# A change to a kernel

A Trainium2 kernel in raw Bass. Each change is traced through the code before it is run; then its result is given, and at the end why.

## The inputs

From the reference program:

~~~python
kernel_name = 'mk_seq_postln_d1_jaxref_r8_7c0e26'
_drawn_inputs = setup_inputs
def setup_inputs(seed: int=0):
    np.random.seed(seed)
    _w = jnp.asarray
    def _L0_attn_setup():
        import jax, jax.numpy as jnp
        import numpy as np
        B, T, D = (1, 256, 512)
        H, G = (32, 8)
        HD = D // H
        REP = H // G
        KV_DIM = 2 * HD * G
        key = jax.random.key(seed)
        k0, k1, k2, k3 = jax.random.split(key, 4)
        x = jax.random.normal(k0, (B, T, D), dtype=jnp.float32)
        Wq = jax.random.normal(k1, (D, D), dtype=jnp.float32) * 0.02
        Wkv = jax.random.normal(k2, (D, KV_DIM), dtype=jnp.float32) * 0.02
        Wo = jax.random.normal(k3, (D, D), dtype=jnp.float32) * 0.02
        bo = jnp.zeros((D,), dtype=jnp.float32)
        return {'x': x, 'Wq': Wq, 'Wkv': Wkv, 'Wo': Wo, 'bo': bo}
    _L0_attn_in = _L0_attn_setup()
    def _L0_ffn_setup():
        import jax, jax.numpy as jnp
        import numpy as np
        B_, S, D_IN, D_OUT = (4, 256, 512, 512)
        N, RANK, ALPHA = (8, 16, 32)
        SCALE = ALPHA / RANK
        key = jax.random.key(seed)
        kx, ka, kb, kw, kbias = jax.random.split(key, 5)
        x = jax.random.normal(kx, (B_, S, D_IN), dtype=jnp.float32)
        lora_A = jax.random.normal(ka, (N, RANK, D_IN), dtype=jnp.float32) * (1.0 / np.sqrt(D_IN))
        lora_B = jax.random.normal(kb, (N, D_OUT, RANK), dtype=jnp.float32) * (1.0 / np.sqrt(RANK))
        W = jax.random.normal(kw, (D_OUT, D_IN), dtype=jnp.float32) * (1.0 / np.sqrt(D_IN))
        bias = jax.random.normal(kbias, (D_OUT,), dtype=jnp.float32) * 0.01
        lora_weights = jnp.full((N,), 1.0 / N, dtype=jnp.float32)
        return {'x': x, 'lora_A': lora_A, 'lora_B': lora_B, 'W': W, 'bias': bias, 'lora_weights': lora_weights}
    _L0_ffn_in = _L0_ffn_setup()
    _d = {'L0_attn_x': _L0_attn_in['x'], 'L0_attn_Wq': _L0_attn_in['Wq'], 'L0_attn_Wkv': _L0_attn_in['Wkv'], 'L0_attn_Wo': _L0_attn_in['Wo'], 'L0_attn_bo': _L0_attn_in['bo'], 'L0_ffn_lora_A': _L0_ffn_in['lora_A'], 'L0_ffn_lora_B': _L0_ffn_in['lora_B'], 'L0_ffn_W': _L0_ffn_in['W'], 'L0_ffn_bias': _L0_ffn_in['bias'], 'L0_ffn_lora_weights': _L0_ffn_in['lora_weights']}
    _x0 = _d['L0_attn_x']
    _d['L0_attn_x'] = jax.random.normal(jax.random.fold_in(jax.random.key(seed), 1), (1, 1024, 512), dtype=_x0.dtype)
    del _x0
    return _d
def setup_inputs(seed=0):
    import zlib
    import numpy as np
    out = dict(_drawn_inputs(seed))
    spreads = {'L0_attn_bo': (0.0, 0.1), 'L0_ffn_lora_weights': (0.125, 0.2)}
    factors = {'L0_attn_Wq': 8.0, 'L0_attn_Wkv': 3.362, 'L0_attn_Wo': 3.759, 'L0_ffn_bias': 8.0}
    for name, (base, spread) in spreads.items():
        noise = np.random.default_rng([zlib.crc32(name.encode()), seed]).standard_normal(out[name].shape)
        drawn = base * np.exp(spread * noise) if base else spread * noise
        out[name] = jnp.asarray(drawn.astype(out[name].dtype))
    for name, factor in factors.items():
        out[name] = (out[name] * factor).astype(out[name].dtype)
    return out
~~~

## The kernel

This version passes the check below. Parts that the changes do not touch are left out, as marked.

~~~python
import numpy as np
import concourse.bass as bass
from concourse import mybir
from contextlib import ExitStack
F32 = mybir.dt.float32
F32R = mybir.dt.float32r
BF16 = mybir.dt.bfloat16
ACT = mybir.ActivationFunctionType
ALU = mybir.AluOpType
AX = mybir.AxisListType.X
P = 128
LOWEST = -3.0e38
# ... lines 13 to 15 left out
def postln_kernel(nc, x, wq, wkv, wo, bo, lora_a, lora_b, w, bias, lora_w, xt, out):
    _, T, D = x.shape
    N_LORA, RANK, _ = lora_a.shape
    HD = 16
    H = D // HD
    G = wkv.shape[2] // HD
    REP = H // G
    NC = D // P
    NT = T // P
    HT = T // 2
    TB = HT // P
    KD = G * HD
    HC = P // HD
# ... lines 29 to 31 left out
    NPART = 3
    ROWS = 6 * HD
    NROW = ROWS + NPART
    NU = 2 * G
    CYCLES = [(u, s, p) for u in range(NU) for s in range(2) for p in range(2 * (u // G) + s + 1)]
    FIRST = [CYCLES.index((u, 0, 0)) for u in range(NU)]
    NCYC = len(CYCLES)
    LEAD = 3
    SLOTS = 5
    NP_BUF = 3
    def half_of(u):
        return u // G
    HQ = HT // 2
# ... lines 45 to 61 left out
    CHUNKS = []
    for u in range(NU):
        for qb in range(TB):
# ... lines 65 to 67 left out
    UNIT_CHUNKS = [sum(1 for ch in CHUNKS if ch[0] < u) for u in range(NU + 1)]
    def chunk_cost(ch):
        _, qb, own, heads = ch
# ... lines 71 to 74 left out
    for ch in CHUNKS:
        COST.append(COST[-1] + chunk_cost(ch))
    def rows_cycle(u):
        return (FIRST[u] - (LEAD if u > 1 else 2)) if u else -1
    ROWS_AT = {rows_cycle(u): u for u in range(1, NU)}
# ... lines 80 to 91 stand in the diff
    BLOCK_CYCLES = 2 * (2 + 1 + 4)
    BY_ACT = ("V", "VT")
    PROJ = [j for j in JOBS if j[0] in ("K", "Q")]
    PROJ_A = sum(1 for j in JOBS[:NJOB_A] if j in PROJ)
    def chunks_of_job(n, part):
        before, due = PLAN_A[n - 1][1] if n else 0, PLAN_A[n][1]
        a, b = (before + (max(before, due) - before) * p // 3 for p in (part, part + 1))
        return range(a, b)
    def nth(job, kinds):
        return sum(1 for j in JOBS[:JOB[job] + 1] if j[0] in kinds)
# ... lines 102 to 108 stand in the diff
        FILL[FIRST[G] + BLOCK_CYCLES * b + at] = job
    assert len(FILL) == len(LATER + STEPS) and max(FILL) < NCYC - 2 and not set(FILL) & set(ROWS_AT)
# ... lines 111 to 130 stand in the diff
    def dve_time(c):
        return DVE_FILL[FILL[c - 1][0]] if c - 1 in FILL else 0
    def level(chunks, cycles):
        total = COST[chunks[-1] + 1] - COST[chunks[0]]
# ... lines 135 to 158 left out
    PV_BANK, MISC = 6, 7
    def place_banks():
# ... lines 161 to 181 left out
        for cyc in range(NCYC):
            if cyc > until:
                held = None
            for j, lot in enumerate(chunks_of_cycle(cyc)):
                for n in lot:
                    take_chunk(n, [bank for bank in oldest if bank != held][0])
                if cyc in FILL and j == (0 if FILL[cyc][0] in LONG else 1):
                    held, until = take_misc(FILL[cyc], cyc)
# ... lines 190 to 196 stand in the diff
            ("T2", 3), ("WO", 2), ("T3", 0), ("WO", 3), ("T3", 1), ("FF", 0), ("T3", 2), ("FF", 1), ("T3", 3),
            ("FF", 2), ("FF", 3)]
    TAIL_ACT = [("T2", 0), ("T2", 1), ("T2", 2), ("N1", 0), ("T2", 3), ("N1", 1), ("T3", 0), ("N1", 2), ("T3", 1),
                ("N1", 3), ("T3", 2), ("N2", 0), ("T3", 3), ("N2", 1), ("N2", 2)]
# ... lines 201 to 207 left out
    def tail_bank(kind, i, k=0):
# ... lines 209 to 212 left out
    with ctx:
        def sb(name, shape, dt=F32):
            return ctx.enter_context(nc.sbuf_tensor(name, shape, dt))
        def sem(name):
            return ctx.enter_context(nc.semaphore(name))
# ... lines 218 to 222 left out
        XT = sb("XT", [P, 2, NC, T], F32R)
        WE = XT[:, 0, :, 0:D]
        WEL = XT[:, 1, :, 0:D]
        CT = XT[:, :, :, D:D + 2 * P].rearrange("p a c (b t) -> p b a c t", b=2)
        X1T = XT[:, :, :, D + 2 * P:D + 4 * P].rearrange("p a c (b t) -> p b a c t", b=2)
        WQ = sb("WQ", [P, 2, NC, D + 2 * KD], F32R)
        QS = sb("QS", [P, SLOTS, REP, HT], BF16)
        KS = sb("KS", [P, G, T], BF16)
        VX = sb("VX", [P, NT, G, 2 * HD])
        PB = sb("PB", [P, NP_BUF, REP, HT])
        parts = sb("parts", [P, 2, NPART, HT], BF16)
        bias_bc = sb("bias_bc", [P, D])
        ident = sb("ident", [P, P])
        ident_bf = sb("ident_bf", [P, P], BF16)
        mask = sb("mask", [P, HT], BF16)
# ... lines 238 to 243 stand in the diff
        NM2 = sb("NM2", [P, 2, TB, REP])
        NMP = sb("NMP", [P, 2, TB, NPART, REP], BF16)
        NMR = sb("NMR", [P, 2, HT], BF16)
        stats = sb("stats", [P, 4, 6])
# ... lines 248 to 264 left out
        norm_order = [(kind, b) for c, (kind, b, _) in FILL.items() if kind in ("WO", "FF")]
        norm_order += [(kind, B0 + i) for kind, i in TAIL if kind in ("WO", "FF")]
        NORM = {job: n for n, job in enumerate(norm_order)}
        PS = ctx.enter_context(nc.psum_tensor("PS", [P, 8, 512], F32))
        scr_q = nc.dram_tensor("scr_q", (2, NC, NPART, P, HT), BF16).ap()
# ... lines 270 to 276 stand in the diff
        wk_in, wq_in, ab_in, w_in, wo_in, bo_in = (sem(n) for n in (
            "wk_in", "wq_in", "ab_in", "w_in", "wo_in", "bo_in"))
        wq_rest_in, wv_in = sem("wq_rest_in"), sem("wv_in")
        consts = sem("consts")
# ... lines 281 to 287 left out
        wq_high, wq_split = sem("wq_high"), sem("wq_split")
        b_scaled = sem("b_scaled")
        wo_high, wo_split = sem("wo_high"), sem("wo_split")
# ... lines 291 to 297 stand in the diff
        max_read = sem("max_read")
        nm_ready = sem("nm_ready")
        nm_parts = sem("nm_parts")
        nm_turned = sem("nm_turned")
        nm_rows = sem("nm_rows")
        nm_in = sem("nm_in")
# ... lines 304 to 321 left out
        def freed(job):
            kind, b, _ = job
            if kind == "rows":
                return nm_rows, b + 1
            if kind in ("T1a", "T1b"):
                return ctx_ready, 2 * b + (2 if kind == "T1b" else 1)
            if kind in ("T2", "WO", "T3", "FF"):
                return {"T2": ct_ready, "WO": y1_read, "T3": x1t_ready, "FF": y2_read}[kind], b + 1
            if kind in BY_ACT:
                return v_read, nth(job, BY_ACT)
            return job_freed, nth(job, DVE_KINDS)
# ... lines 333 to 342 stand in the diff
            return wq_raw[:, :, k * P:(k + 1) * P]
        x_v = x.rearrange("a (h b p) d -> (a h) p b d", h=2, p=P)
        out_v = out.rearrange("a (b p) d -> (a b) p d", p=P)
        block = ctx.enter_context(nc.Block())
        @block.sync
        def _(sp):
            def load_turned(h):
                half = slice(h * HT, (h + 1) * HT)
                for c in range(NC):
                    sp.dma_start(XR[:, c, half], xt[c * P:(c + 1) * P, half]).then_inc(x_in[h][c], 16)
# ... lines 353 to 358 left out
            def parts_to_dram(n):
                kind, h, c = PROJ[n]
                sp.wait_ge(parts_ready, n + 1)
# ... lines 362 to 366 left out
            def load_keys(h, groups, landed):
                parts_landed(PROJ.index(("K", h, 0)))
                src = scr_k[h].rearrange("a (d g) t -> a d g t", g=G)[:, :, groups, :]
                for k, a in enumerate((0, 0, 0, 1, 1, 2)):
                    sp.dma_start(KS[k * HD:(k + 1) * HD, groups, h * HT:(h + 1) * HT], src[a]).then_inc(landed, 16)
            def load_queries(u):
                h, g = divmod(u, G)
                slot = u % SLOTS
                c, j0 = divmod(g * REP, HC)
                if u >= SLOTS:
                    sp.wait_ge(scores, SCORE_BANKS[FIRST[u - SLOTS + 1]])
                parts_landed(PROJ.index(("Q", h, c)))
                row = 0
                for run in (3, 2, 1):
                    sp.dma_start(QS[row:row + run * HD, slot, :, :],
                                 scr_q[h, c, 0:run].rearrange("a (d j) t -> (a d) j t", j=HC)[:, j0:j0 + REP, :])\
                        .then_inc(qs_in[slot], 16)
                    row += run * HD
            def move_maxima(u):
                sp.wait_ge(nm_rows, u + 1)
                for a in range(NPART):
                    sp.dma_start(QS[ROWS + a:ROWS + a + 1, u % SLOTS, :, :], NMR[a * REP:(a + 1) * REP, u % 2, :])\
                        .then_inc(nm_in, 16)
# ... lines 390 to 410 stand in the diff
                if cyc in WO_AT:
                    c = slice(2 * WO_AT.index(cyc), 2 * WO_AT.index(cyc) + 2)
                    sp.dma_start(wo_raw[:, c, :], wo.rearrange("(c p) n -> p c n", p=P)[:, c, :]).then_inc(wo_in, 16)
                if cyc == LORA_AT:
# ... lines 415 to 419 left out
                if cyc in X_AT:
                    for c in range(2 * NC):
                        sp.wait_ge(*x_split(c // NC, c % NC))
                    for b in range(2 * X_AT.index(cyc), 2 * X_AT.index(cyc) + 2):
                        sp.dma_start(X[:, b, :], x_v[b // TB][:, b % TB, :]).then_inc(x_back, 16)
                if cyc in W_AT:
                    sp.wait_ge(wq_split, NC)
# ... lines 427 to 441 left out
        def _(pool):
            step = [0]
            def link(ins):
                step[0] += 1
                ins.then_inc(pool_step, 1)
                pool.wait_ge(pool_step, step[0])
            def constant(ins, n):
                ins.then_inc(consts, 1)
                pool.wait_ge(consts, n)
            def low_part(n):
                pool.wait_ge(rest_split, n + 1)
                s = n % 2
                nc.gpsimd.tensor_tensor(parts[:, s, 2, :], rest[:, s, :], parts[:, s, 1, :], ALU.subtract)\
                    .then_inc(parts_ready, 1)
# ... lines 456 to 467 left out
                                        ALU.subtract).then_inc(wq_split, 1)
            def x_low_half(h, c):
                half = slice(h * HT, (h + 1) * HT)
# ... lines 471 to 476 stand in the diff
            nc.gpsimd.tensor_tensor(WQ[:, 1, :, D + KD:D + 2 * KD], wv_raw,
                                    WQ[:, 0, :, D + KD:D + 2 * KD].bitcast(F32), ALU.subtract).then_inc(wv_split, 1)
# ... lines 479 to 487 stand in the diff
                nc.gpsimd.tensor_tensor(WEL[:, c, :], w_raw[:, c, :], WE[:, c, :].bitcast(F32), ALU.subtract)\
                    .then_inc(we_split, 1)
            def residual_input(b):
# ... lines 491 to 496 left out
                nc.gpsimd.tensor_tensor(WQ[:, 1, c, 0:D], wo_raw[:, c, :], WQ[:, 0, c, 0:D].bitcast(F32),
                                        ALU.subtract).then_inc(wo_split, 1)
            def split_maxima(u):
# ... lines 500 to 506 stand in the diff
                link(nc.gpsimd.tensor_copy(NMP[:, par, :, 1, :], NM2[:, par, :, :]))
                nc.gpsimd.tensor_tensor(NMP[:, par, :, 2, :], NM2[:, par, :, :], NMP[:, par, :, 1, :],
                                        ALU.subtract).then_inc(nm_parts, 1)
# ... lines 510 to 549 left out
        def _(act):
            def act_job(n):
                kind, h, c = JOBS[n]
                if kind == "WE":
                    act.wait_ge(*freed(JOBS[n]))
                    nc.scalar.activation(WE[:, c, :], w_raw[:, c, :], ACT.Copy).then_inc(we_high, 1)
                    return
                act.wait_ge(job_done, n + 1)
                if kind == "V":
                    nc.scalar.activation(vT, job_bank(n), ACT.Copy).then_inc(v_read, 1)
                elif kind == "VT":
                    nc.scalar.activation(VX[:, h * TB:(h + 1) * TB, :, 0:HD],
                                         job_bank(n).rearrange("p (b g d) -> p b g d", b=TB, d=HD), ACT.Copy)\
                        .then_inc(v_read, 1)
                else:
# ... lines 565 to 581 stand in the diff
                    act.wait_ge(we_split, NC)
                if u >= G + 4:
                    act.wait_ge(wo_split, NC)
                cols = slice(s * HQ, (s + 1) * HQ)
                nc.scalar.activation(RAW[:, u, cols], PS[:, PV_BANK, cols], ACT.Copy).then_inc(raw_out, 1)
            def context_high(b, bank):
# ... lines 588 to 590 left out
                nc.scalar.activation(CT[:, b % 2, 0, :, :], blocks(PS[:, bank, :]), ACT.Copy).then_inc(ct_hi, 1)
            def x1_high(b, bank):
# ... lines 593 to 595 left out
                nc.scalar.activation(X1T[:, b % 2, 0, :, :], blocks(PS[:, bank, :]), ACT.Copy).then_inc(x1_hi, 1)
            def scaled(result, n, ready):
                s = slice(n % 4, n % 4 + 1)
                act.wait_ge(ln_root, n + 1)
                nc.scalar.activation(result, Y(n), ACT.Identity, bias=shift[:, s], scale=rstd[:, s])                    .then_inc(ready, 1)
# ... lines 601 to 609 left out
            def wq_high_half(k):
                act.wait_ge(wq_rest_in if k else wq_in, 16)
                nc.scalar.activation(wq_part(0, k), wq_part_raw(k), ACT.Copy).then_inc(wq_high, 1)
            def wo_high_half(c):
                act.wait_ge(wo_in, 32)
                act.wait_ge(job_done, JOB[("Q", 1, NC - 1)] + 1)
                nc.scalar.activation(WQ[:, 0, c, 0:D], wo_raw[:, c, :], ACT.Copy).then_inc(wo_high, 1)
            def x_high_half(h, c):
                half = slice(h * HT, (h + 1) * HT)
                act.wait_ge(x_in[h][c], 16)
                nc.scalar.activation(XT[:, 0, c, half], XR[:, c, half], ACT.Copy).then_inc(x_high, 1)
            act.wait_ge(wk_in, 16)
            nc.scalar.activation(WQ[:, 0, :, D:D + KD], wk_raw, ACT.Copy).then_inc(wk_high, 1)
            for c in range(NC):
                x_high_half(0, c)
# ... lines 625 to 643 stand in the diff
                if cyc - 2 in LAST_OF:
                    evacuate(*LAST_OF[cyc - 2])
                for k in range(len(pieces(cyc))):
                    e = SCORE_BANKS[cyc] + k
                    act.wait_ge(scores, e + 1)
                    nc.scalar.activation(PB[:, cyc % NP_BUF, k, :], PS[:, score_bank(e), :], ACT.Exp, scale=SCALE)\
                        .then_inc(probs, 1)
                    kind, b, _ = FILL.get(cyc - 2, ("", 0, 0))
                    if k == 0 and kind == "WO":
                        first_norm(b)
# ... lines 654 to 660 stand in the diff
                if FILL.get(cyc - 1) in PROJ:
                    middle_part(PROJ.index(FILL[cyc - 1]))
                if kind == "T2":
                    context_high(b, MISC_BANK[job])
# ... lines 665 to 681 left out
        def _(dve):
            step = [0]
            def link(ins):
                step[0] += 1
                ins.then_inc(dve_step, 1)
                dve.wait_ge(dve_step, step[0])
            def chunk_max(n):
                u, qb, own, heads = CHUNKS[n]
# ... lines 690 to 693 left out
                if not own:
                    nc.vector.tensor_reduce(part[:, j0:j1, 0:1], bank, AX, ALU.max).then_inc(max_read, 1)
# ... lines 696 to 698 left out
                if n >= 2:
                    dve.wait_ge(max_read, n - 1)
                for j in heads:
                    last = nc.vector.tensor_tensor_reduce(
# ... lines 703 to 705 left out
                last.then_inc(max_read, 1)
                if n + 1 == UNIT_CHUNKS[u + 1]:
                    finish_maxima(u)
            def finish_maxima(u):
                par = u % 2
                dve.wait_ge(max_read, UNIT_CHUNKS[u + 1])
                if u >= 2:
                    dve.wait_ge(nm_parts, u - 1)
# ... lines 714 to 722 left out
                nc.vector.tensor_tensor(NMP[:, par, :, 2, :], NM2[:, par, :, :], NMP[:, par, :, 1, :],
                                        ALU.subtract).then_inc(nm_parts, 1)
            def dve_job(n):
# ... lines 726 to 732 left out
                else:
                    dve.wait_ge(act_copied, nth(JOBS[n], HIGH_KINDS))
                if kind in ("K", "Q"):
# ... lines 736 to 739 left out
                    if m < 2:
                        dve.wait_ge(rest_split, m + 1)
                        dve.wait_ge(*freed(JOBS[n]))
                        nc.vector.tensor_tensor(parts[:, s, 2, :], rest[:, s, :], parts[:, s, 1, :], ALU.subtract)\
                            .then_inc(parts_ready, 1)
                else:
                    nc.vector.tensor_tensor(w_raw[:, c, :], bank, w_raw[:, c, :], ALU.add).then_inc(job_freed, 1)
            def normalise_context(b, k, bank):
# ... lines 748 to 753 left out
                nc.vector.tensor_tensor(CTX[b % 2][:, k * D // 2:(k + 1) * D // 2].rearrange("p (h d) -> p h d", d=HD),
                                        heads[:, :, 0:HD], rec[:, n % 4, :].unsqueeze(2)
                                        .broadcast_to([P, H // 2, HD]), ALU.mult).then_inc(ctx_ready, 1)
# ... lines 757 to 765 left out
            def y_free(n):
                m = n - 1 if n < 2 * TB else n - 4
                if m >= 0 and (n < 2 * TB or m >= 2 * TB):
                    dve.wait_ge(x1_ready, sum(1 for kind, _ in norm_order[:m + 1] if kind == "WO"))
                    dve.wait_ge(out_ready, sum(1 for kind, _ in norm_order[:m + 1] if kind == "FF"))
            def moments(n):
                s = n % 4
                for read, count in zip((y1_read, y2_read), residuals):
                    if count:
                        dve.wait_ge(read, count)
# ... lines 776 to 786 left out
            def first_residual(b, bank):
# ... lines 788 to 791 left out
                nc.vector.tensor_tensor(Y(n), PS[:, bank, :], X[:, b, :], ALU.add).then_inc(y1_read, 1)
                residuals[0] += 1
            def second_residual(b, bank):
# ... lines 795 to 798 left out
                nc.vector.tensor_tensor(Y(n), PS[:, bank, :], X1B[b % 2], ALU.add).then_inc(y2_read, 1)
                residuals[1] += 1
            def x_low_half(h, c):
                half = slice(h * HT, (h + 1) * HT)
                dve.wait_ge(x_high, h * NC + c + 1)
                nc.vector.tensor_tensor(XT[:, 1, c, half], XR[:, c, half], XT[:, 0, c, half].bitcast(F32),
                                        ALU.subtract).then_inc(x_split(h, c)[0], 1)
            nc.vector.memset(Z[:, :], 0.0).then_inc(zeros, 1)
            dve.wait_ge(wk_high, 1)
            nc.vector.tensor_tensor(WQ[:, 1, :, D:D + KD], wk_raw, WQ[:, 0, :, D:D + KD].bitcast(F32), ALU.subtract)\
                .then_inc(wk_split, 1)
            for c in range(NC):
                x_low_half(0, c)
# ... lines 812 to 828 stand in the diff
                    normalise_context(b, int(kind == "T1b"), MISC_BANK[job])
                if kind == "WO":
                    first_residual(b, MISC_BANK[job])
                if kind == "FF":
# ... lines 833 to 859 left out
        def _(pe):
            def was_read(user):
                if user in FREED_BY_JOB:
                    pe.wait_ge(*freed(user))
                elif user is not None:
                    pe.wait_ge(max_read, user + 1)
            def chunk_scores(n):
# ... lines 867 to 876 stand in the diff
                width = (qb + 1) * P if own else HT
                k0 = h * HT if own else 0
                was_read(CHUNK_BEHIND[n])
                for k, j in enumerate(heads):
                    last = nc.tensor.matmul(PS[:, CHUNK_BANK[n], k * width:(k + 1) * width],
                                            QS[0:ROWS, u % SLOTS, j, qb * P:(qb + 1) * P],
                                            KS[0:ROWS, g, k0:k0 + width], start=True, stop=True)
                last.then_inc(max_scores, 1)
            def turn_maxima(u):
                was_read(MISC_BEHIND["rows", u, 0])
                pe.wait_ge(nm_parts, u + 1)
                for qb in range(TB):
                    last = nc.tensor.matmul(PS[0:NPART * REP, MISC_BANK["rows", u, 0], qb * P:(qb + 1) * P],
# ... lines 890 to 895 stand in the diff
                terms = [(c, a, b) for c in range(NC) for a, b in ((0, 0), (0, 1), (1, 0))]
                for k in share(part, parts, len(terms)):
                    c, a, b = terms[k]
                    if ready is not None and (a, b) == (0, 0):
                        pe.wait_ge(*ready(c))
                    last = nc.tensor.matmul(bank, lhs(a, c), rhs(b, c), start=(k == 0), stop=(k == len(terms) - 1))
                return last
            def pe_job(n, part, parts=3):
# ... lines 904 to 906 left out
                if part == 0:
                    if n >= NJOB_A:
                        was_read(MISC_BEHIND[JOBS[n]])
                    elif n >= RING:
                        pe.wait_ge(*freed(JOBS[n - RING]))
                if kind in ("K", "V", "Q"):
                    if part == 0:
                        pe.wait_ge(*{"K": (wk_split, 1), "V": (wv_split, 1), "Q": (wq_split, c + 1)}[kind])
# ... lines 915 to 918 left out
                    last = halves(bank, lambda a, cc: WQ[:, a, cc, col:col + P],
                                  lambda a, cc: XT[:, a, cc, half], part, parts,
                                  (lambda cc: x_split(h, cc)) if kind == "K" else None)
                elif kind == "VT":
                    if part == 0:
                        pe.wait_ge(*freed(("V", h, 0)))
                    for b in share(part, parts, TB):
                        last = nc.tensor.transpose(bank[:, b * P:(b + 1) * P], vT[:, b * P:(b + 1) * P], ident[:, :])
                elif kind == "WE":
                    if part == parts - 1:
                        pe.wait_ge(b_scaled, 1)
                        last = nc.tensor.matmul(bank, a_raw[:, c * P:(c + 1) * P], bT, start=True, stop=True)
                if part == parts - 1:
                    last.then_inc(job_done, 1)
            def pe_step(kind, b, bank, part, parts=3):
                h, qb = divmod(b, TB)
                bank = PS[:, bank, :]
                if kind in ("T1a", "T1b"):
                    g0 = 4 * int(kind == "T1b")
                    if part == 0:
                        pe.wait_ge(raw_out, 2 * (h * G + g0 + 3) + qb // 2 + 1)
                    for g in share(part, parts, 4):
                        last = nc.tensor.transpose(bank[:, g * P:(g + 1) * P],
                                                   RAW[:, h * G + g0 + g, qb * P:(qb + 1) * P], ident[:, :])
                    done = t1_done
                elif kind in ("T2", "T3"):
                    if part == 0:
                        pe.wait_ge(*((ctx_ready, 2 * b + 2) if kind == "T2" else (x1_ready, b + 1)))
                    src = (CTX if kind == "T2" else X1)[b % 2]
                    for c in share(part, parts, NC):
                        last = nc.tensor.transpose(bank[:, c * P:(c + 1) * P], src[:, c * P:(c + 1) * P],
                                                   ident[:, :])
                    done = t2_done if kind == "T2" else t3_done
                elif kind == "WO":
                    if part == 0:
                        pe.wait_ge(ct_ready, b + 1)
                        pe.wait_ge(wo_split, NC)
                    last = halves(bank, lambda a, c: CT[:, b % 2, a, c, :], lambda a, c: WQ[:, a, c, 0:D],
                                  part, parts)
                    done = wo_done
                else:
                    if part == 0:
                        pe.wait_ge(x1t_ready, b + 1)
                        pe.wait_ge(we_split, NC)
                    last = halves(bank, lambda a, c: X1T[:, b % 2, a, c, :],
                                  lambda a, c: (WEL if a else WE)[:, c, :], part, parts)
                    done = ffn_done
                if part == parts - 1:
                    last.then_inc(done, 1)
            def run_idle(count):
                for _ in range(count):
                    nc.tensor.matmul(PS[:, MISC, :], Z[:, 0:P], Z[:, :], start=True, stop=True)
            pe.wait_ge(zeros, 1)
            run_idle(9)
            pe.wait_ge(consts, 1)
            for n in range(NJOB_A):
                for part in range(3):
# ... lines 976 to 985 stand in the diff
                if cyc not in FILL:
                    return
                kind, b, _ = job = FILL[cyc]
                long = kind in LONG
                if not long and head % 2 == 0:
                    return
                part, parts = (head, REP) if long else (head // 2, 2)
# ... lines 993 to 998 left out
            def accumulate(cyc):
# ... lines 1000 to 1003 left out
                if cyc == 0:
                    pe.wait_ge(*freed(FIRST_BEHIND[PV_BANK]))
                if p == 0 and u + s:
                    pe.wait_ge(raw_out, 2 * u + s)
                for k, (i, heads, skip) in enumerate(pieces(cyc)):
                    width = HQ - skip
                    for n, j in enumerate(heads):
                        last = nc.tensor.matmul(PS[32 * j:32 * j + 32, PV_BANK, s * HQ + skip:(s + 1) * HQ],
# ... lines 1012 to 1014 left out
                last.then_inc(pv_done, 1)
            def piece_scores(cyc, k):
# ... lines 1017 to 1020 left out
                if e < ST_BANKS:
                    pe.wait_ge(*freed(FIRST_BEHIND[score_bank(e)]))
                elif WIDE <= e < WIDE + MAX_BANKS:
                    pe.wait_ge(max_read, len(CHUNKS))
# ... lines 1025 to 1028 left out
                elif e >= ST_BANKS:
                    pe.wait_ge(probs, e - ST_BANKS + 1)
                nc.tensor.matmul(PS[:, score_bank(e), :], KS[0:NROW, u % G, kb * P:(kb + 1) * P],
                                 QS[0:NROW, u % SLOTS, heads[0]:heads[-1] + 1, s * HQ + skip:(s + 1) * HQ],
# ... lines 1033 to 1042 stand in the diff
                    if j < len(pieces(cyc)):
                        piece_scores(cyc, j)
                    filler(cyc, j)
                if cyc:
# ... lines 1047 to 1049 left out
            pe.wait_ge(max_read, len(CHUNKS))
            pe.wait_ge(probs, SCORE_BANKS[NCYC - 1])
            pe.wait_ge(*freed(MISC_ORDER[-1]))
            for n, (kind, i) in enumerate(TAIL):
# ... lines 1054 to 1064 left out
                if kind in ("T2", "T3") and i >= 2:
                    pe.wait_ge(*freed((kind, b - 2, 0)))
                if kind == "T3" and i < 2:
                    pe.wait_ge(*freed(("T2", b + 2, 0)))
                if kind == "WO" and i >= 2:
                    pe.wait_ge(*freed((kind, b - 2, 0)))
# ... lines 1071 to 1077 left out
def kernel(**inputs):
# ... lines 1079 to 1094 left out
    for name in _INS:
        a = _np.ascontiguousarray(laid[name])
        arrays[f"in_{name}_dram"] = a
        args.append(nc.dram_tensor(f"in_{name}_dram", a.shape, _mybir.dt.from_np(a.dtype), kind="ExternalInput").ap())
    for i, (shape, dtype) in enumerate(_OUTS):
        dt = _mybir.dt.from_np(_np.dtype(dtype))
        args.append(nc.dram_tensor(f"out_{i}_dram", shape, dt, kind="ExternalOutput").ap())
# ... lines 1102 to 1105 left out
~~~

## The check

Each version is built for the chip and then run in the instruction-level simulator with its race detector on. The run must end, and the outputs must be finite and agree with the reference within bounds. A version can fail by a data race, a semaphore race, a deadlock, NaN or inf, wrong values, a read of memory that it has not written, or a refusal by the build. The simulator fills memory that was never written with NaN and refuses most reads of bytes that still belong to an earlier tile.

## Change 1, to the kernel above

~~~diff
--- before.py
+++ after.py
@@ -80,12 +80,12 @@
     SCORE_BANKS = [0]
     for c in range(NCYC):
         SCORE_BANKS.append(SCORE_BANKS[-1] + len(pieces(c)))
-    PLAN_A = [(("K", 0, 0), 0), (("Q", 0, 0), 0), (("V", 0, 0), 0), (("Q", 0, 1), 0), (("VT", 0, 0), 0)]
-    PLAN_A += [(("Q", 0, 2), 2), (("K", 1, 0), 7), (("V", 1, 0), 11), (("Q", 0, 3), 14), (("VT", 1, 0), 16)]
+    PLAN_A = [(("K", 0, 0), 0), (("Q", 0, 0), 0), (("V", 0, 0), 0), (("Q", 0, 1), 4), (("VT", 0, 0), 5),
+              (("Q", 0, 2), 12), (("K", 1, 0), 16)]
     JOBS = [job for job, _ in PLAN_A]
     NJOB_A = len(JOBS)
-    ROWS0_AFTER = JOBS.index(("V", 1, 0))
-    LATER = [("Q", 1, c) for c in range(NC)] + [("WE", 0, c) for c in range(NC)]
+    LATER = [("Q", 0, 3), ("V", 1, 0), ("Q", 1, 0), ("VT", 1, 0), ("Q", 1, 1), ("WE", 0, 0), ("Q", 1, 2),
+             ("WE", 0, 1), ("Q", 1, 3), ("WE", 0, 2), ("WE", 0, 3)]
     JOBS += LATER
     JOB = {job: n for n, job in enumerate(JOBS)}
     RING = 4
@@ -102,7 +102,7 @@
     DVE_KINDS = ("K", "Q", "WE")
     HIGH_KINDS = ("K", "Q")
     STEPS = [(kind, b, 0) for b in range(TB) for kind in ("T1a", "T1b", "T2", "WO", "T3", "FF")]
-    FILL = dict(zip((2, 5, 8, 11, 13, 14, 16, 17), LATER))
+    FILL = dict(zip((2, 4, 5, 7, 8, 10, 11, 13, 14, 16, 17), LATER))
     for n, job in enumerate(STEPS):
         b, k = divmod(n, 6)
         at = ((0, 2, 5, 7, 10, 13) if b < TB - 1 else (0, 1, 3, 6, 9, 11))[k]
@@ -111,20 +111,20 @@
     assert list(FILL) == sorted(FILL)
     POOL_AT = {c + 1: [("low", PROJ.index(job))] for c, job in FILL.items() if job in PROJ}
     for b in range(TB):
-        POOL_AT.setdefault((22, 23, 24, 25)[b], []).append(("x", b))
-        POOL_AT.setdefault(3 * b + 14, []).append(("wo", b))
-        POOL_AT.setdefault((26, 29, 30, 31)[b], []).append(("x", TB + b))
+        POOL_AT.setdefault((19, 22, 24, 25)[b], []).append(("x", b))
+        POOL_AT.setdefault((16, 19, 22, 24)[b], []).append(("wo", b))
+        POOL_AT.setdefault((29, 29, 31, 32)[b], []).append(("x", TB + b))
         c = [c for c, job in FILL.items() if job == ("WO", b, 0)][0] + 2
         while on_diagonal(c):
             c += 1
         POOL_AT.setdefault(c, []).append(("bias", b))
-    WO_AT, LORA_AT, W_AT, SCALE_AT, X_AT = (1, 2), 4, (5, 7), 10, (8, 10, 13, 16)
+    WO_AT, LORA_AT, W_AT, SCALE_AT, X_AT = (1, 2), 3, (5, 7), 8, (8, 10, 13, 16)
     for c, job in FILL.items():
         if job[0] == "WE":
             POOL_AT.setdefault(c + 3, []).append(("we", job[2]))
-    WO_HIGH_AT = [3 * c + 13 for c in range(NC)]
-    PE_FILL = {"T1a": 520, "T1b": 520, "T2": 520, "T3": 520, "WE": 480}
-    DVE_FILL = {"T1a": 700, "T1b": 700, "T2": 600, "T3": 600, "WE": 700, "Q": 950, "WO": 1850, "FF": 1850}
+    WO_HIGH_AT = [15, 18, 21, 23]
+    PE_FILL = {"T1a": 520, "T1b": 520, "T2": 520, "T3": 520, "WE": 480, "VT": 300}
+    DVE_FILL = {"T1a": 700, "T1b": 700, "T2": 600, "T3": 600, "WE": 700, "Q": 950, "V": 0, "VT": 0, "WO": 1850, "FF": 1850}
     def pe_time(c):
         kind = FILL[c][0] if c in FILL else None
         return HT * len(pieces(c)) * (1 + 1.1) / 2.4 + (PE_FILL.get(kind, 2600) if kind else 0)
@@ -190,7 +190,8 @@
             if cyc in ROWS_AT:
                 held, until = take_misc(("rows", ROWS_AT[cyc], 0), cyc)
         return chunk_bank, chunk_behind, misc_bank, misc_behind
-    LONG = ("Q", "WO", "FF")
+    LONG = ("Q", "V", "WO", "FF")
+    DIRECT_BANKS = (0, 1, MISC, 2)
     CHUNK_BANK, CHUNK_BEHIND, MISC_BANK, MISC_BEHIND = place_banks()
     B0 = TB
     TAIL = [("T1", 0), ("T1", 1), ("T2", 0), ("T2", 1), ("T1", 2), ("WO", 0), ("T1", 3), ("T2", 2), ("WO", 1),
@@ -238,6 +239,9 @@
         Z = sb("Z", [P, HT], BF16)
         scrap = sb("scrap", [P, 2, HT], BF16)
         coef = sb("coef", [P, 1])
+        SEL = PB[:, NP_BUF - 1, :, :].rearrange("p j t -> p (j t)")[:, 0:(REP + 1) * NPART * ROWS // 2]
+        SELS = SEL.bitcast(BF16).rearrange("p (j a r) -> p j a r", j=REP + 1, a=NPART)
+        SEL_Q, SEL_K = SELS[:, 0:REP, :, :], SELS[:, REP, :, :]
         XR = X[:, :, :].rearrange("p b d -> p (b d)").rearrange("p (c t) -> p c t", c=NC)
         MX = sb("MX", [P, 2, TB, REP, 2])
         NM = sb("NM", [P, 2, TB, REP])
@@ -270,7 +274,7 @@
         scr_k = nc.dram_tensor("scr_k", (2, NPART, KD, HT), BF16).ap()
         zeros = sem("zeros")
         x_high = sem("x_high")
-        x_low = [sem(f"x_low{n}") for n in ("0", "1_dve", "1_pool")]
+        x_low = [sem(f"x_low{h}") for h in range(2)]
         x_back = sem("x_back")
         we_high, we_split = sem("we_high"), sem("we_split")
         x_in = [[sem(f"x_in{h}{c}") for c in range(NC)] for h in range(2)]
@@ -291,7 +295,10 @@
         rest_split = sem("rest_split")
         parts_ready = sem("parts_ready")
         parts_out = [sem(f"parts_out{b}") for b in range(2)]
-        ks_first = sem("ks_first")
+        sel_ready = sem("sel_ready")
+        moved = sem("moved")
+        moved_act, moved_dve = sem("moved_act"), sem("moved_dve")
+        first_row, odd_rows = sem("first_row"), sem("odd_rows")
         ks_in = [sem(f"ks_in{h}") for h in range(2)]
         qs_in = [sem(f"qs_in{s}") for s in range(SLOTS)]
         max_scores = sem("max_scores")
@@ -333,10 +340,12 @@
         MISC_ORDER = [("rows", 0, 0)] + [FILL[c] if c in FILL else ("rows", ROWS_AT[c], 0)
                                          for c in range(NCYC) if c in FILL or c in ROWS_AT]
         FREED_BY_JOB = set(MISC_ORDER)
+        def rows_turned(u):
+            return REP + u
         def blocks(bank):
             return bank.rearrange("p (c t) -> p c t", c=NC)
         def x_split(h, c):
-            return (x_low[0], c + 1) if h == 0 else (x_low[1 + c // 2], c % 2 + 1)
+            return x_low[h], c + 1
         def wq_part(half, k):
             return WQ[:, half, :, k * P:(k + 1) * P]
         def wq_part_raw(k):
@@ -390,21 +399,16 @@
             def store(b):
                 sp.wait_ge(out_ready, b + 1)
                 sp.dma_start(out_v[b], OUT[b % 2]).then_inc(out_done[b % 2], 16)
+            load_turned(1)
             for n in range(PROJ_A):
-                if JOB[PROJ[n]] == ROWS0_AFTER + 1:
-                    move_maxima(0)
                 parts_to_dram(n)
-                if n == 0:
-                    load_turned(1)
                 if n == 1:
-                    load_keys(0, slice(0, 2), ks_first)
-                    load_queries(0)
                     load_queries(1)
-                    load_keys(0, slice(2, G), ks_in[0])
-                if n == 3:
+                    load_keys(0, slice(1, G), ks_in[0])
+                if n == 2:
                     load_queries(2)
                     load_queries(3)
-                if n == 4:
+                if n == 3:
                     load_queries(4)
             load_keys(1, slice(0, G), ks_in[1])
             for cyc, (u, s, p) in enumerate(CYCLES):
@@ -471,6 +475,16 @@
                 pool.wait_ge(x_high, h * NC + c + 1)
                 nc.gpsimd.tensor_tensor(XT[:, 1, c, half], XR[:, c, half], XT[:, 0, c, half].bitcast(F32),
                                         ALU.subtract).then_inc(x_split(h, c)[0], 1)
+            heads_of = ident_bf[:, :].rearrange("p (d j) -> p j d", j=HC)[:, 0:REP, :]
+            keys_of = ident_bf[:, :].rearrange("p (d g) -> p g d", g=G)[:, 0, :]
+            link(nc.gpsimd.memset(SEL, 0.0))
+            for a, runs in enumerate(((0, 1, 2), (3, 4), (5,))):
+                for k in runs:
+                    nc.gpsimd.tensor_copy(SEL_K[:, a, k * HD:(k + 1) * HD], keys_of).then_inc(sel_ready, 1)
+            for a, runs in enumerate(((0, 3, 5), (1, 4), (2,))):
+                for k in runs:
+                    nc.gpsimd.tensor_copy(SEL_Q[:, :, a, k * HD:(k + 1) * HD], heads_of).then_inc(sel_ready, 1)
+            pool.wait_ge(sel_ready, 12)
             constant(nc.gpsimd.memset(KS[ROWS:NROW, :, :].rearrange("p g t -> p (g t)").bitcast(F32), ONE_ONE), 5)
             constant(nc.gpsimd.memset(VX[:, :, :, HD:2 * HD], 1.0), 6)
             pool.wait_ge(wv_high, 1)
@@ -479,9 +493,11 @@
             wq_low(1)
             wq_low(2)
             wq_low(3)
-            x_low_half(1, 2)
-            x_low_half(1, 3)
-            for n in range(2, PROJ_A):
+            for c in range(NC):
+                x_low_half(1, c)
+                if c == 1:
+                    low_part(2)
+            for n in range(3, PROJ_A):
                 low_part(n)
             def split_w(c):
                 pool.wait_ge(we_high, c + 1)
@@ -500,7 +516,7 @@
                 par = u % 2
                 pool.wait_ge(nm_ready, u + 1)
                 if u >= 2:
-                    pool.wait_ge(nm_turned, u - 1)
+                    pool.wait_ge(nm_turned, rows_turned(u - 2))
                 link(nc.gpsimd.tensor_copy(NMP[:, par, :, 0, :], NM[:, par, :, :]))
                 link(nc.gpsimd.tensor_tensor(NM2[:, par, :, :], NM[:, par, :, :], NMP[:, par, :, 0, :],
                                              ALU.subtract))
@@ -565,17 +581,29 @@
                     m = PROJ.index((kind, h, c))
                     if m >= 2:
                         act.wait_ge(parts_out[m % 2], 16 * (m // 2))
+                    if m in (2, 3):
+                        act.wait_ge(moved, 1 + REP * (m - 2))
                     nc.scalar.activation(parts[:, m % 2, 0, :], job_bank(n), ACT.Copy).then_inc(act_copied, 1)
             def middle_part(n):
                 act.wait_ge(*freed(PROJ[n]))
                 nc.scalar.activation(parts[:, n % 2, 1, :], rest[:, n % 2, :], ACT.Copy).then_inc(rest_split, 1)
             def turn_rows(u):
-                act.wait_ge(nm_turned, u + 1)
-                if u >= 2:
-                    act.wait_ge(nm_in, 16 * NPART * (u - 1))
+                act.wait_ge(nm_turned, rows_turned(u))
+                if u >= 3:
+                    act.wait_ge(nm_in, 16 * NPART * (u - 2))
                 nc.scalar.activation(NMR[0:NPART * REP, u % 2, :], PS[0:NPART * REP, MISC_BANK["rows", u, 0], :],
                                      ACT.Copy)\
                     .then_inc(nm_rows, 1)
+            def direct_keys():
+                act.wait_ge(moved, 1)
+                nc.scalar.activation(KS[0:ROWS, 0, 0:HT], PS[0:ROWS, MISC, :], ACT.Copy).then_inc(moved_act, 1)
+            def direct_queries(j):
+                act.wait_ge(moved, 2 + j)
+                nc.scalar.activation(QS[0:ROWS, 0, j, :], PS[0:ROWS, DIRECT_BANKS[j], :], ACT.Copy).then_inc(moved_act, 1)
+            def direct_rows(j, ready):
+                act.wait_ge(nm_turned, j + 1)
+                nc.scalar.activation(QS[ROWS:NROW, 0, j, :], PS[ROWS:NROW, DIRECT_BANKS[j], :], ACT.Copy)\
+                    .then_inc(ready, 1)
             def evacuate(u, s):
                 act.wait_ge(pv_done, last_of(u, s) + 1)
                 if u >= G:
@@ -625,19 +653,29 @@
             wq_high_half(0)
             act.wait_ge(wv_in, 16)
             nc.scalar.activation(WQ[:, 0, :, D + KD:D + 2 * KD], wv_raw, ACT.Copy).then_inc(wv_high, 1)
-            for n in range(NJOB_A):
-                act_job(n)
-                if JOBS[n] in PROJ:
-                    middle_part(PROJ.index(JOBS[n]))
-                if n == 0:
-                    wq_high_half(1)
-                    wq_high_half(2)
-                if n == 1:
-                    wq_high_half(3)
-                    for c in range(NC):
-                        x_high_half(1, c)
-                if n == ROWS0_AFTER:
-                    turn_rows(0)
+            act_job(JOB["K", 0, 0])
+            middle_part(0)
+            wq_high_half(1)
+            act_job(JOB["Q", 0, 0])
+            middle_part(1)
+            direct_keys()
+            wq_high_half(2)
+            wq_high_half(3)
+            for j in (0, 2):
+                direct_queries(j)
+            act_job(JOB["V", 0, 0])
+            for c in range(NC):
+                x_high_half(1, c)
+                if c == 1:
+                    act_job(JOB["Q", 0, 1])
+                    middle_part(2)
+            act_job(JOB["VT", 0, 0])
+            act_job(JOB["Q", 0, 2])
+            middle_part(3)
+            act_job(JOB["K", 1, 0])
+            middle_part(4)
+            direct_rows(0, first_row)
+            direct_rows(2, nm_rows)
             for cyc in range(NCYC):
                 if cyc >= NP_BUF:
                     act.wait_ge(pv_done, cyc - NP_BUF + 1)
@@ -654,7 +692,7 @@
                     if k == (0 if cyc < NCYC - 1 else len(pieces(cyc)) - 1) and kind == "FF":
                         second_norm(b)
                 kind, b, _ = job = FILL.get(cyc, ("", 0, 0))
-                if job in PROJ:
+                if job in PROJ or kind in BY_ACT:
                     act_job(JOB[job])
                 if FILL.get(cyc - 2, ("",))[0] == "WE":
                     act_job(JOB[FILL[cyc - 2]])
@@ -812,17 +850,20 @@
             dve.wait_ge(wq_high, 1)
             nc.vector.tensor_tensor(wq_part(1, 0), wq_part_raw(0), wq_part(0, 0).bitcast(F32), ALU.subtract)\
                 .then_inc(wq_split, 1)
+            dve.wait_ge(consts, 3)
             for n in range(NJOB_A):
                 for part in range(3):
                     if part == 2:
                         dve_job(n)
                     for k in chunks_of_job(n, part):
-                        if k == 0:
-                            dve.wait_ge(consts, 3)
                         chunk_max(k)
-                if n == 1:
-                    x_low_half(1, 0)
-                    x_low_half(1, 1)
+                if JOBS[n] == ("V", 0, 0):
+                    for j in (1, 3):
+                        dve.wait_ge(moved, 2 + j)
+                        nc.vector.tensor_copy(QS[0:ROWS, 0, j, :], PS[0:ROWS, DIRECT_BANKS[j], :]).then_inc(moved_dve, 1)
+            for j in (1, 3):
+                dve.wait_ge(nm_turned, j + 1)
+                nc.vector.tensor_copy(QS[ROWS:NROW, 0, j, :], PS[ROWS:NROW, DIRECT_BANKS[j], :]).then_inc(odd_rows, 1)
             for cyc in range(NCYC):
                 kind, b, _ = job = FILL.get(cyc - 1, ("", 0, 0))
                 if kind in ("T1a", "T1b"):
@@ -867,10 +908,12 @@
                 u, qb, own, heads = CHUNKS[n]
                 h, g = divmod(u, G)
                 if n == UNIT_CHUNKS[u]:
-                    pe.wait_ge(qs_in[u % SLOTS], 48 * (u // SLOTS + 1))
                     if u == 0:
-                        pe.wait_ge(ks_first, 96)
-                    if u == 2:
+                        pe.wait_ge(moved_act, 1 + REP // 2)
+                        pe.wait_ge(moved_dve, REP // 2)
+                    else:
+                        pe.wait_ge(qs_in[u % SLOTS], 48 * (u // SLOTS + (u % SLOTS > 0)))
+                    if u == 1:
                         pe.wait_ge(ks_in[0], 96)
                     if u == G:
                         pe.wait_ge(ks_in[1], 96)
@@ -890,6 +933,28 @@
                                             NMP[:, u % 2, qb, :, :].rearrange("p a j -> p (a j)"),
                                             ident_bf[:, :], start=True, stop=True)
                 last.then_inc(nm_turned, 1)
+            def direct(lhs, slot, bank):
+                for a in range(NPART):
+                    last = nc.tensor.matmul(PS[0:ROWS, bank, :], lhs[:, a, :], parts[:, slot, a, :],
+                                            start=(a == 0), stop=(a == NPART - 1))
+                last.then_inc(moved, 1)
+            def direct_keys():
+                pe.wait_ge(parts_ready, 1)
+                pe.wait_ge(sel_ready, 12)
+                direct(SEL_K, 0, MISC)
+            def direct_queries():
+                pe.wait_ge(parts_ready, 2)
+                for j in range(REP):
+                    if DIRECT_BANKS[j] == MISC:
+                        pe.wait_ge(moved_act, 1)
+                    direct(SEL_Q[:, j, :, :], 1, DIRECT_BANKS[j])
+            def direct_rows():
+                pe.wait_ge(nm_parts, 1)
+                for j in range(REP):
+                    for qb in range(TB):
+                        last = nc.tensor.matmul(PS[ROWS:NROW, DIRECT_BANKS[j], qb * P:(qb + 1) * P],
+                                                NMP[:, 0, qb, :, j], ident_bf[:, :], start=True, stop=True)
+                    last.then_inc(nm_turned, 1)
             def share(part, parts, count):
                 return range(count * part // parts, count * (part + 1) // parts)
             def halves(bank, lhs, rhs, part, parts, ready=None):
@@ -976,10 +1041,11 @@
                     pe_job(n, part)
                     for k in chunks_of_job(n, part):
                         chunk_scores(k)
-                if n == 0:
-                    run_idle(4)
-                if n == ROWS0_AFTER:
-                    turn_maxima(0)
+                if JOBS[n] == ("Q", 0, 0):
+                    direct_keys()
+                if JOBS[n] == ("V", 0, 0):
+                    direct_queries()
+            direct_rows()
             pe.wait_ge(consts, 6)
             FIRST_BEHIND = {3 + n % RING: JOBS[n] for n in range(NJOB_A - RING, NJOB_A)}
             def filler(cyc, head):
@@ -1033,10 +1099,12 @@
                                  start=True, stop=True).then_inc(scores, 1)
             for cyc, (u, _, _) in enumerate(CYCLES):
                 if cyc == 0:
+                    run_idle(3)
+                    pe.wait_ge(first_row, 1)
                     pe.wait_ge(nm_rows, 1)
-                    run_idle(4)
-                if cyc == FIRST[u]:
-                    pe.wait_ge(nm_in, 16 * NPART * (u + 1))
+                    pe.wait_ge(odd_rows, REP // 2)
+                elif cyc == FIRST[u]:
+                    pe.wait_ge(nm_in, 16 * NPART * u)
                 for j, lot in enumerate(chunks_of_cycle(cyc)):
                     for n in lot:
                         chunk_scores(n)
~~~

### Trace

1. The diff, hunk by hunk.
- `PLAN_A`: 7 jobs with dues 0,0,0,4,5,12,16. `LATER` gains Q03, V10 and VT10. `FILL` gets 11 cycles.
- `POOL_AT`, `WO_HIGH_AT`, `SCALE_AT` and the time tables are retimed.
- `LONG` gains "V"; `DIRECT_BANKS = (0, 1, MISC, 2)`.
- `SEL` is an alias inside `PB[:, 2]`.
- `x_low` becomes one semaphore per half. New semaphores are `sel_ready`, `moved`, `moved_act`, `moved_dve`, `first_row` and `odd_rows`. `rows_turned(u) = REP + u`.
- SP: unit 0's queries, keys of group 0 and maxima are no longer loaded by DMA.
- Pool: it builds SEL and takes over all of x's second low half.
- ACT and DVE: they move keys, queries and maxima rows straight from PSUM into KS and QS.
- PE: `direct_keys`, `direct_queries`, `direct_rows`; new waits at unit starts; `run_idle(3)` moves above the wait for `nm_rows`.

2. Schedule numbers. H = 512/16 = 32, G = 8, REP = 4, HT = 512, ROWS = 96, NROW = 99. `FIRST[u]` is 3u for the first half, so the `ROWS_AT` cycles up to 20 are 1, 3, 6, 9, 12, 15, 18. The FILL cycles 2,4,5,7,8,10,11,13,14,16,17 are disjoint from them, and 11 jobs meet 11 cycles. This closes.

3. SEL. 5·3·96/2 = 720 fp32 of the 2048 in PB slot 2, and 1440 bf16 after the bitcast, which matches the rearrange. `heads_of` is [P,4,16] and `keys_of` is [P,16], matching their targets. There are 6 + 6 copies, so `sel_ready` reaches 12. The memset is linked before them.
Is PB slot 2 overwritten too early? ACT first writes it in cycle 2. Before that, `act_job` for m = 3 waits `moved` >= 1+4 = 5, which is every SEL read. Closed.

4. Slots of `parts`. K00 is m=0 (slot 0) and Q00 is m=1 (slot 1). Could Q01 (m=2) overwrite slot 0 while `direct_keys` reads it? `act.wait_ge(moved, 1 + REP * (m - 2))` gives 1 for m=2 and 5 for m=3. Both close. The middle part stands behind the same wait on ACT, and the low part follows through `rest_split`.

5. Unit 0's keys and queries. `moved` counts 1 for keys and 2..5 for queries. ACT waits 1, then 2 and 4; DVE waits 3 and 5. `moved_act` ends at 3 = 1 + REP//2 and `moved_dve` at 2. Chunk 0 waits for both, so banks 0, 1 and 2 have been read out before the first chunk writes them. In MISC, query j=2 waits `moved_act` 1, which is the key read. Closed.

6. Query counts. `48 * (u // SLOTS + (u % SLOTS > 0))`: u=1 gives 48; u=5 gives 48, the first DMA into slot 0; u=6 gives 96. `nm_in` is 48·u at unit u, since unit 0 is no longer moved by DMA. `rows_turned(1)` = 5, after the four increments of `direct_rows`. These agree.

7. Deadlock in phase A. PE runs K, Q, `direct_keys`, V, `direct_queries`, Q01, and so on. ACT issues `wq_high_half(1)` to `(3)` before it waits for queries, so pool can supply `wq_split`. V needs `wv_split`, whose `wv_high` is issued earlier on ACT. VT00 (n=4) waits for K00's bank, which is freed early. No cycle is visible in the printed lines.

8. `direct_rows`. It waits only `pe.wait_ge(nm_parts, 1)`, then writes partitions 96 to 98, columns 0..511, of banks 0, 1, 7 and 2. Which chunks may still sit in banks 0 to 2? Unit 0 has 1+2+4+4 = 11 chunks, from widths 128, 256, 384 and 512. The old code agrees: it called `turn_maxima(0)` after due 11. So `nm_parts` = 1 follows chunk 10. The new plan issues chunks up to 15 before `direct_rows`: for the last job (12 to 16) the parts take 12, then 13, then 14 and 15.
On DVE, part 2 runs `dve_job(n)` and then the maxima of 14 and 15. That job waits for ACT's copy of K10, and in DVE's order these reads come after it and after `finish_maxima(0)`.

9. Does another PE wait cover those reads? The last is `was_read(CHUNK_BEHIND[15])`, which concerns the earlier user of chunk 15's bank and so cannot cover chunk 15 itself. The body of `place_banks` is partly left out, but in phase A jobs hold banks 3 to 6 (`3 + n % RING`), so chunks have 0 to 2, with 7 as MISC. All four are rewritten by `direct_rows`. PE's writes are therefore unordered with DVE's reads of at least chunk 15 in the same bank and the quadrant of partitions 96 to 127. The Trainium skill's PSUM page says that hardware neither arbitrates nor stalls such an access and that it raises a collision. This is a data race.

10. `run_idle(3)`. The printed PE order after `direct_rows` is `pe.wait_ge(consts, 6)`, then at cycle 0 `run_idle(3)`, then `first_row`, `nm_rows` and `odd_rows`. `run_idle` writes `PS[:, MISC, :]` with products of Z, all zeros. ACT's `direct_rows(2, nm_rows)` reads `PS[ROWS:NROW, MISC, :]`, since `DIRECT_BANKS[2]` is MISC, after `nm_turned` >= 3.
Is that read ordered before the idle matmuls? The only signal of it is `nm_rows`, and PE waits for it after `run_idle`. The old code had that wait first. The skill says matmuls start and complete in program order, so the zeros follow the rows at once and may replace head 2's maxima before ACT copies them. This is a second data race, in plain sight.

11. Remaining places. The chunks of cycle 0 wait for `first_row`, `nm_rows` 1 and `odd_rows` 2, so they do not overtake the other row reads. The 96-to-99 operands start on a quadrant boundary on both sides, and matmul output at partition 96 is a legal column tile.

12. Weighing. Everything before `direct_rows` closes. `direct_rows` then overwrites banks whose chunk maxima have not been proven read, and the idle matmuls overwrite MISC before ACT's read is awaited. No semaphore orders either pair on any schedule, so the race detector should report one of them before wrong values reach the output. The forecast is a data race, met first in `direct_rows`, with the MISC overwrite directly behind it.

Verdict before the run: it fails with a data race (chance of passing: 4 in 100).

### Result

The version failed with a data race.

~~~text
PsumBankConflict: PSUM bank conflict (core 0): PE WRITE(PS) and the earlier DVE READ(PS) both use PSUM bank 1, partitions 96-127, and nothing orders them: the earlier instruction is DVE instruction #67 and engine PE is only synchronized with DVE instructions through #64.
Prior Instruction I-1922 : DVE TENSOR_TENSOR_REDUCE_ADD_MAX out=[dt.bfloat16@scrap_set+768:[[1024, 128], [1, 256]], dt.float32@MX_set+47:[[64, 128], [1, 1]]] in=[dt.float32@PS_set+768:[[4096, 128], [1, 256]], dt.bfloat16@mask_set+256:[[512, 128], [1, 256]], -300000000000000000000000000000000000000, 1] isa_opcode=174 verify=True op_name=TENSOR_TENSOR_REDUCE_ADD_MAX rd1_en=True subdim=0 shape=CustomDveShape.TTSS imm2=0.0 row=1 perf_max=0 stateful=False 
Current Instruction I-3256 :  PE Matmult out=[dt.float32@PS_set+393728:[[4096, 3], [1, 128]]] in=[dt.bfloat16@ident_bf_set:[[128, 128], [1, 128]], dt.bfloat16@NMP_set+1:[[96, 128], [4, 3]]] start_tensor_calc=True stop_tensor_calc=True tile_size=(128, 32) tile_position=(0, 96) 
~~~

## Trying a fix

Steps 8 and 9 found this fault. PE's write at PS_set+393728 is head 1 of `direct_rows`, bank 1; DVE #67's read, by MX_set+47, is chunk 13 of unit 1, past the synchronized #64. The same slip, found in step 10, is mended at `run_idle(3)`.

~~~diff
--- before.py
+++ after.py
@@ -951,4 +951,5 @@
             def direct_rows():
                 pe.wait_ge(nm_parts, 1)
+                pe.wait_ge(max_read, PLAN_A[-1][1])
                 for j in range(REP):
                     for qb in range(TB):
@@ -1100,7 +1101,7 @@
             for cyc, (u, _, _) in enumerate(CYCLES):
                 if cyc == 0:
-                    run_idle(3)
                     pe.wait_ge(first_row, 1)
                     pe.wait_ge(nm_rows, 1)
+                    run_idle(3)
                     pe.wait_ge(odd_rows, REP // 2)
                 elif cyc == FIRST[u]:
~~~

Sixteen chunks are issued before `direct_rows`, and DVE reads all sixteen before it waits for `nm_turned`, so the wait for 16 covers banks 0 to 2 and cannot form a cycle. After `nm_rows` 1, ACT has copied the rows in MISC, so the idle zeros are harmless. The later counts of `nm_turned`, `nm_in` and `qs_in` agree. What remains is a fault hidden in left-out lines or in the retimed fill cycles. Chance of passing: 82 in 100.

The patched version passed the check.

The run confirms the two edits together; neither was tested alone, and the patched version was not run on a chip. The patch cures both faults. It gives up the idle matmuls' overlap with ACT's copy of MISC. They could instead stand before `direct_rows`, where head 2's queries have already left MISC. "banks 0 to 2" rests on the left-out `place_banks`.

## Why change 1 failed

The deciding rule is the Trainium skill's PSUM page: TensorE and VectorE in one bank and quadrant at once raise PSUM_COLLISION, even on different columns. A chip could be harmed too, by that error or by scores overwritten in partitions 96 to 98 (not run). Before the change `turn_maxima(0)` wrote only one bank, MISC, where no chunk of phase A stood, and the idle matmuls of cycle 0 stood below the wait for `nm_rows`.

The trace in hindsight. Steps 8 and 9 decided it: dues of 16 against unit 0's 11 chunks, and a wait on `nm_parts` alone. The trace named "at least chunk 15"; the message shows chunk 13, which the same argument leaves uncovered. Both steps lean on the left-out `place_banks` for chunk banks 0 to 2; the message bears out bank 1 for chunk 13.

Step 10's second fault follows from the code but was not reached by the failing run. The patched version does not have it, since the idle matmuls now follow the wait for `nm_rows`.

To carry over. When a change makes PE write results into PSUM banks that also rotate among earlier work, count which items were issued by then and check that the wait covers the last reader of every such bank in the quadrants being written, not just the data being written.
